# A change to a kernel

A Trainium2 kernel in raw Bass. Each change is traced through the code before it is run; then its result is given, and at the end why.

## The inputs

From the reference program:

~~~python
kernel_name = 'mk_gnn_ffn_d1_gnn_r8_d13a0a'
~~~

The reference program's inputs, by name, type and shape:

~~~text
x: float32 [6250, 256]
src: int32 [206250]
dst: int32 [206250]
edge_type_8: int32 [206250]
node_type_5: int32 [6250]
L0_gnn_basis0: float32 [4, 256, 256]
L0_gnn_comp0: float32 [8, 4]
L0_gnn_root0: float32 [256, 256]
L0_gnn_bias0: float32 [256]
L0_gnn_basis1: float32 [4, 256, 256]
L0_gnn_comp1: float32 [8, 4]
L0_gnn_root1: float32 [256, 256]
L0_gnn_bias1: float32 [256]
L0_gnn_lin_w: float32 [5, 256, 256]
L0_gnn_lin_b: float32 [5, 256]
L0_ffn_gamma: float32 [256]
L0_ffn_beta: float32 [256]
L0_ffn_Wr: float32 [256, 8]
L0_ffn_br: float32 [8]
L0_ffn_W1: float32 [8, 256, 512]
L0_ffn_b1: float32 [8, 512]
L0_ffn_W2: float32 [8, 512, 256]
L0_ffn_b2: float32 [8, 256]
~~~

## The kernel

This version passes the check below. Parts that the changes do not touch are left out, as marked.

~~~python
from contextlib import ExitStack
import math
import concourse.bass as bass
from concourse import mybir
ALU = mybir.AluOpType
ACT = mybir.ActivationFunctionType
AX = mybir.AxisListType
F32 = mybir.dt.float32
BF16 = mybir.dt.bfloat16
I32 = mybir.dt.int32
U32 = mybir.dt.uint32
P = 128
N, D, E, R, NBASIS, TYPES = 6250, 256, 206250, 8, 4, 5
EXPERTS, HID = 8, 512
EPS = 1e-5
HALVES = D // P
HCH = HID // P
BD = 64
SLOTS = BD * R
BLOCKS = -(-N // BD)
PAIRS = -(-N // P)
NPAD = PAIRS * P
LAST = N - (PAIRS - 1) * P
MEAN = E / N
START = 1
RUN = 3
TILES = 18
CAP = TILES * P
EROWS, ECOLS = 125, E // 125
EWINDOWS = E // CAP + 2
PADLEN, PADROWS = EWINDOWS * CAP - E, 6
PADKEY = float(BLOCKS * SLOTS)
GROUP = 7
GROUPS = PAIRS // GROUP
PARTS = 3
MROWS = BLOCKS * SLOTS + 2 * P
MCOLS = D + 1
def tile_windows():
    out = []
    for k in range(TILES):
        a, b = P * k / MEAN, (P * k + P - 1) / MEAN
        spread = 4.5 * math.sqrt(MEAN - 1) / MEAN
        out.append((max(0, math.floor(a - spread * math.sqrt(a) - 0.5)),
                    min(BD, math.ceil(b + spread * math.sqrt(b) + 0.5) + 1)))
    return out
WIN = tile_windows()
HOT_AT = [R * sum(hi - lo for lo, hi in WIN[:k]) for k in range(TILES + 1)]
HOT_MAX = R * max(hi - lo for lo, hi in WIN)
class Chain:
    def __init__(self, eng, sem):
        self.eng, self.sem, self.base, self.n = eng, sem, 0, 0
    def begin(self, base):
        self.base, self.n = base, 0
    def link(self, ins):
        self.n += 1
        ins.then_inc(self.sem, 1)
        self.eng.wait_ge(self.sem, self.base + self.n)
def build(nc, x, src, dst, etype, ntype, basis0, comp0, root0, bias0, basis1, comp1, root1, bias1,
          lin_w, lin_b, gamma, beta, Wr, br, W1, b1, W2, b2, out):
    with ExitStack() as ctx:
        def sb(name, shape, dt):
            return ctx.enter_context(nc.sbuf_tensor(name, shape, dt))
        def sem(name):
            return ctx.enter_context(nc.semaphore(name))
        def dram(name, shape, dt):
            return nc.dram_tensor(name, shape, dt, kind="Internal").ap()
        key_d = dram("key_d", (EWINDOWS * CAP,), F32)
        src_d = dram("src_d", (EWINDOWS * CAP,), F32)
        table = [dram("table0", (NPAD, PARTS * D), BF16), dram("table1", (NPAD, PARTS * D), BF16)]
        idx_d = dram("idx_d", (P, BLOCKS, TILES), I32)
        rel_d = dram("rel_d", (P, BLOCKS, TILES), F32)
        inv_d = dram("inv_d", (BLOCKS, SLOTS), F32)
        featT = sb("featT", [P, HALVES, NPAD], F32)
        slot = sb("slot", [P, TILES, PARTS * D], BF16)
        wrel = sb("wrel", [P, R, HALVES, D], F32)
        scaled = sb("scaled", [P, HALVES, R, P], F32)
        basis = scaled[:, :, :, :].rearrange("p a r n -> p (a r n)").rearrange(
            "p (b k e) -> p b k e", b=NBASIS, k=HALVES)
        ffn_w = sb("ffn_w", [P, HALVES * EXPERTS * HID + EXPERTS * HCH * D], F32)
        w1_sb = ffn_w[:, 0:HALVES * EXPERTS * HID].rearrange("p (e k h) -> p e k h", e=EXPERTS, k=HALVES)
        w2_sb = ffn_w[:, HALVES * EXPERTS * HID:].rearrange("p (e c d) -> p e c d", e=EXPERTS, c=HCH)
        linw_sb = sb("linw_sb", [P, TYPES, HALVES, D], F32)
        root_sb = sb("root_sb", [P, HALVES, D], F32)
        wr_sb = sb("wr_sb", [P, HALVES, EXPERTS], F32)
# ... lines 85 to 92 left out
        ident = sb("ident", [P, P], F32)
        ones_b = sb("ones_b", [P, P], BF16)
        ones_f = sb("ones_f", [P, P], F32)
# ... lines 96 to 115 left out
        idle = sb("idle", [P, 1], F32)
# ... lines 117 to 126 left out
        o = sb("o", [P, D], F32)
        def carve(t, at, n):
            return t[:, at:at + n]
        GW = GROUP * D
        xg = [carve(ffn_w, i * GW, GW).rearrange("p (t d) -> p t d", t=GROUP) for i in range(2)]
# ... lines 132 to 141 left out
        early = slot[:, :, :].rearrange("p t d -> p (t d)").bitcast(F32)
# ... lines 143 to 149 left out
        rel_all = hot[:, :, :].rearrange("p a c -> p (a c)").bitcast(F32)[:, 0:BLOCKS * TILES].rearrange(
            "p (b t) -> p b t", t=TILES)
        padt = [inv[0:PADROWS, :, :].rearrange("p a c -> p (a c)")[:, 0:PADLEN // PADROWS],
                act[0:PADROWS, :, :, :].rearrange("p a c n -> p (a c n)")[:, 0:PADLEN // PADROWS]]
        limit_col = sb("limit_col", [P, 1], F32)
        limit_row = x1[:, 0:BLOCKS]
        before = x1[:, P:P + BLOCKS]
        found = sb("found", [P, 4], F32)
        row_i = sb("row_i", [P, 1], I32)
        start_i = sb("start_i", [P, 1], I32)
        bank = [ctx.enter_context(nc.psum_tensor(f"bank{i}", [P, 512], F32)) for i in range(8)]
        S = bank[0:2]
        T, T2, C = bank[2], bank[3], bank[4]
        HP = bank[4:6]
        YP = bank[6:8]
        raw_in = [sem(f"raw_in{i}") for i in range(3)]
        s_const = sem("s_const")
        weights_in = sem("weights_in")
        basis_in = [sem(f"basis_in{i}") for i in range(2)]
        ffn_in = sem("ffn_in")
# ... lines 170 to 172 left out
        s_count = sem("s_count")
        row_ready = sem("row_ready")
        rows_in = sem("rows_in")
        start_ready = sem("start_ready")
        win_in = sem("win_in")
        win_rel = sem("win_rel")
        win_T = sem("win_T")
        win_copied = sem("win_copied")
        tables_ready = sem("tables_ready")
        tables_out = sem("tables_out")
        pool_waited = sem("pool_waited")
        s_dve = sem("s_dve")
        s_wrel = sem("s_wrel")
        xg_in = [sem(f"xg_in{i}") for i in range(2)]
        g_stat = sem("g_stat")
        g_norm = sem("g_norm")
        g_var = sem("g_var")
        g_std = sem("g_std")
        ln_var = sem("ln_var")
        ln_std = sem("ln_std")
        margin_done = sem("margin_done")
# ... lines 194 to 200 left out
        g_out = [sem(f"g_out{i}") for i in range(2)]
        idx_in = [sem(f"idx_in{i}") for i in range(2)]
        gathered = [sem(f"gathered{k}") for k in range(TILES)]
        used = {k: sem(f"used{k}") for k in range(RUN - 1, TILES, RUN)}
        hot_ready = sem("hot_ready")
        sc_ready = sem("sc_ready")
# ... lines 207 to 214 left out
        parts_out = sem("parts_out")
# ... lines 216 to 228 left out
        wfT_done = sem("wfT_done")
        h_ps = sem("h_ps")
        h_act = sem("h_act")
        y_ps = sem("y_ps")
        y_acc = sem("y_acc")
        b2_ps = sem("b2_ps")
        o_done = sem("o_done")
        out_done = sem("out_done")
        N_WEIGHTS = 12
        def summed(eng, G, h, back=0):
            eng.wait_ge(used[TILES - 1], G * 2 + (START + h + 1 - back))
        block = ctx.enter_context(nc.Block())
        x_g = x[0:(GROUPS - 1) * GROUP * P, :].rearrange("(g t p) d -> g p t d", t=GROUP, p=P)
        tab_g = table[0].rearrange("(g t p) d -> g p t d", t=GROUP, p=P)
        tab_p = table[1].rearrange("(g p) d -> g p d", p=P)
        inv_p = inv_d.rearrange("(g a) s -> g a s", a=2)
        @block.sync
        def _(sp):
            for q in (relu_done, rest_done, o_done, mid_done, lo_done, znT_done, lin_acc, *used.values()):
                sp.sem_inc(q, START)
            for i, a in enumerate((dst, etype, src)):
                sp.dma_start(raw[:, i, :], a.rearrange("(p c) -> p c", p=EROWS)).then_inc(raw_in[i], 16)
            def load_group(i, g):
                if not isinstance(g, int) or g >= 2:
                    sp.wait_ge(g_norm, g - 1)
                if isinstance(g, int) and g == GROUPS - 1:
                    base = g * GROUP * P
                    sp.dma_start(xg[i][:, 0:GROUP - 1, :], x[base:base + (GROUP - 1) * P, :].rearrange(
                        "(t p) d -> p t d", p=P)).then_inc(xg_in[i], 16)
                    sp.dma_start(xg[i][0:LAST, GROUP - 1, :], x[N - LAST:N, :]).then_inc(xg_in[i], 16)
                else:
                    src_ap = x_g[g] if isinstance(g, int) else x_g[bass.ds(g, 1), :, :, :].rearrange(
                        "a p t d -> (a p) t d")
                    sp.dma_start(xg[i], src_ap).then_inc(xg_in[i], 16)
            load_group(0, 0)
            load_group(1, 1)
# ... lines 265 to 284 left out
            def store_group(i, g):
                sp.wait_ge(g_hi, g + 1)
                sp.wait_ge(g_mid, g + 1)
                sp.wait_ge(g_lo, g + 1)
                dst_ap = tab_g[g] if isinstance(g, int) else tab_g[bass.ds(g, 1), :, :, :].rearrange(
                    "a p t d -> (a p) t d")
                sp.dma_start(dst_ap, gparts[i].rearrange("p t q d -> p t (q d)")).then_inc(g_out[i], 16)
            with sp.Fori(0, (GROUPS - 1) // 2 - 1) as g2:
                for i in range(2):
                    store_group(i, g2 * 2 + i)
                    load_group(i, g2 * 2 + i + 2)
            store_group(0, GROUPS - 3)
            load_group(0, GROUPS - 1)
            store_group(1, GROUPS - 2)
            store_group(0, GROUPS - 1)
            sp.wait_ge(tables_ready, 1)
            sp.dma_start(idx_d, idx_all[:, :, :]).then_inc(tables_out, 16)
            sp.dma_start(rel_d, rel_all).then_inc(tables_out, 16)
            sp.wait_ge(tables_out, 32)
            def load_edges(h, G, p):
                summed(sp, G, h, back=2)
                b = p * 2 + h
                cut = bass.ds(b, 1)
                sp.dma_start(idx[:, h, :], idx_d[:, cut, :].rearrange("p a t -> p (a t)")).then_inc(idx_in[h], 16)
                sp.dma_start(rel[:, h, :], rel_d[:, cut, :].rearrange("p a t -> p (a t)")).then_inc(idx_in[h], 16)
            def store_inv(p):
                sp.wait_ge(sc_ready, p * 2 + 2)
                sp.dma_start(inv_p[bass.ds(p, 1), :, :], inv[0:1, :, :]).then_inc(inv_out, 16)
            for h in range(2):
                load_edges(h, 0, 0)
            with sp.Fori(1, PAIRS) as p:
                for h in range(2):
                    load_edges(h, p, p)
                store_inv(p - 1)
            store_inv(PAIRS - 1)
            for i in range(2):
                sp.wait_ge(g_out[i], 16 * (4 - i))
            sp.wait_ge(g_Tc, GROUPS)
            sp.dma_start(w1_sb.rearrange("p e k h -> p (e k) h"),
# ... lines 324 to 332 left out
            def load_inv(h, G, p):
                sp.wait_ge(sc_ready, (G * 2 + h) - 1)
                sp.dma_start(inv[:, h, :], inv_p[bass.ds(p, 1), h, :].rearrange(
                    "a s -> (a s)").partition_broadcast(P)).then_inc(inv_in[h], 16)
            def load_nodes(p, n=P):
                sp.wait_ge(lin_acc, START + 6 * p)
                at = bass.ds(p * P, n)
                sp.dma_start(xcur[0:n, :], x[at, :]).then_inc(node_in, 16)
                sp.dma_start(ntcol[0:n, :], ntype[at].rearrange("(p a) -> p a", a=1)).then_inc(node_in, 16)
                sp.dma_start(ntrow[:, 0:n], ntype[at].partition_broadcast(TYPES)).then_inc(node_in, 16)
            for h in range(2):
                load_edges(h, PAIRS, 0)
                load_inv(h, PAIRS, 0)
            with sp.Fori(1, PAIRS) as p:
                for h in range(2):
                    load_edges(h, p + PAIRS, p)
                    load_inv(h, p + PAIRS, p)
                load_nodes(p - 1)
            load_nodes(PAIRS - 1, LAST)
            sp.wait_ge(out_done, 16 * PAIRS)
        @block.gpsimd
        def _(gp):
            def plain():
                gp.sem_inc(pool_waited, 1)
            gp.memset(padt[0], PADKEY)
            gp.memset(padt[1], 0.0).then_inc(s_const, 1)
# ... lines 359 to 369 left out
            gp.iota(pid[:, :], [[0, 1]], base=0, channel_multiplier=1, allow_small_or_imprecise_dtypes=True)
            gp.memset(ident[:, :], 0.0).then_inc(s_const, 1)
            gp.wait_ge(s_const, 2)
            gp.affine_select(out=ident[:, :], in_=ident[:, :], compare_op=ALU.not_equal, fill=1.0, base=0,
                             pattern=[[-1, P]], channel_multiplier=1).then_inc(s_const, 1)
            gp.wait_ge(row_ready, 1)
            gp.wait_ge(edges_out, 64)
            gp.indirect_dma_start(out=rows, out_offset=None, in_=key_d[0:E].rearrange("(p c) -> p c", c=ECOLS),
                                  in_offset=bass.IndirectOffsetOnAxis(ap=row_i[0:BLOCKS, 0:1], axis=0)).then_inc(rows_in, 16)
            gp.wait_ge(start_ready, 1)
            for i, a in enumerate((key_d, src_d)):
                gp.indirect_dma_start(out=win[:, i, :], out_offset=None,
                                      in_=a.rearrange("(p c) -> p c", c=CAP),
                                      in_offset=bass.IndirectOffsetOnAxis(ap=start_i[0:BLOCKS, 0:1], axis=1)).then_inc(win_in, 16)
            def mid(i, g):
                gp.wait_ge(g_rest, g + 1)
                gp.wait_ge(g_out[i], 16 * ((g - i) // 2) if isinstance(g, int) else 8 * (g - i))
                gp.tensor_copy(gparts[i][:, :, 1, :], grest).then_inc(g_mid, 1)
            mid(0, 0)
            mid(1, 1)
            with gp.Fori(1, (GROUPS - 1) // 2) as g2:
                for i in range(2):
                    gp.wait_ge(g_rest, g2 * 2 + i + 1)
                    gp.wait_ge(g_out[i], g2 * 16)
                    plain()
                    gp.tensor_copy(gparts[i][:, :, 1, :], grest).then_inc(g_mid, 1)
            mid(0, GROUPS - 1)
            def gathers(layer, G):
                blocks = [gp.snap(G * 2 + (START + h)) for h in range(2)]
                for h in range(2):
                    n = blocks[h]
                    gp.wait_ge(idx_in[h], G * 32 + 32)
                    for k in range(TILES):
                        if k % RUN == 0:
                            gp.wait_ge(used[k + RUN - 1], n)
                            plain()
                        gp.indirect_dma_start(out=slot[:, k, :], out_offset=None, in_=table[layer],
                                              in_offset=bass.IndirectOffsetOnAxis(ap=idx[:, h, k:k + 1], axis=0)).then_inc(gathered[k], 16)
            for i in range(2):
                gp.wait_ge(g_out[i], 16 * (4 - i))
            with gp.Fori(0, PAIRS) as p:
                gathers(0, p)
            gp.wait_ge(parts_out, 16 * PAIRS)
            with gp.Fori(PAIRS, 2 * PAIRS) as p:
                gathers(1, p)
        @block.scalar
        def _(act_):
            sc = nc.scalar
            def norm_group(i, g):
                act_.wait_ge(g_var, g + 1)
                sc.activation(gvar[:, :], gvar[:, :], ACT.Sqrt, bias=eps_col[:, :]).then_inc(g_std, 1)
                act_.wait_ge(g_stat, g + 1)
                if not isinstance(g, int) or g >= 2:
                    act_.wait_ge(g_Tc, g - 1)
# ... lines 424 to 429 left out
                if not isinstance(g, int) or g >= 2:
                    act_.wait_ge(g_out[i], 8 * (g - i))
                sc.activation(gparts[i][:, :, 0, :], xn[i], ACT.Copy).then_inc(g_hi, 1)
                for j in range(4):
# ... lines 434 to 446 left out
            act_.wait_ge(weights_in, 16 * N_WEIGHTS)
            def relu(layer, G, p):
                act_.wait_ge(tr_done, G + 1)
                if layer == 0:
                    act_.wait_ge(hT_done, p)
                    act_.wait_ge(feat_saved, p)
                for k in range(HALVES):
                    last = sc.activation(hcur[:, k, :], T[:, k * P:(k + 1) * P], ACT.Relu,
                                         bias=bias_sb[layer][:, k:k + 1])
                last.then_inc(relu_done, 1)
            def publish(p):
                act_.wait_ge(hT_done, p + 1)
                act_.wait_ge(parts_out, p * 16)
                sc.activation(parts[:, 0, :], T2[:, 0:D], ACT.Copy).then_inc(hi_done, 1)
                act_.wait_ge(rest_done, START + p + 1)
                sc.activation(parts[:, 1, :], rest[:, :], ACT.Copy).then_inc(mid_done, 1)
                act_.wait_ge(lo_done, START + p + 1)
                act_.wait_ge(mid_done, START + p + 1)
                act_.dma_start(tab_p[bass.ds(p, 1), :, :].rearrange("a p d -> (a p) d"),
                               parts[:, :, :].rearrange("p q d -> p (q d)")).then_inc(parts_out, 16)
            relu(0, 0, 0)
            publish(0)
# ... lines 469 to 471 left out
            def dense(p, n=P):
# ... lines 473 to 484 left out
                for e in range(EXPERTS):
# ... lines 486 to 492 left out
                    if e == 4:
                        act_.wait_ge(wfT_ps, p + 1)
                        sc.activation(wfT[:, :], T2[0:EXPERTS, 256:256 + P], ACT.Copy).then_inc(wfT_done, 1)
                act_.wait_ge(o_done, START + p + 1)
                act_.dma_start(out[bass.ds(p * P, n), :], o[0:n, :]).then_inc(out_done, 16)
            dense(0)
            with act_.Fori(1, PAIRS - 1) as p:
                dense(p)
            dense(PAIRS - 1, LAST)
            act_.wait_ge(out_done, 16 * PAIRS)
        @block.vector
        def _(dve):
            v = nc.vector
            ch = Chain(dve, s_dve)
            def plain():
                v.memset(idle[:, :], 0.0)
            dve.wait_ge(s_const, 3)
            for i in range(3):
                dve.wait_ge(raw_in[i], 16)
            v.scalar_tensor_tensor(out=edge_f[:, 0, :], in0=raw[:, 0, :], scalar=float(R), in1=raw[:, 1, :],
                                   op0=ALU.mult, op1=ALU.add).then_inc(edges_f, 1)
            v.tensor_copy(edge_f[:, 1, :], raw[:, 2, :]).then_inc(edges_f, 1)
            dve.wait_ge(edges_f, 2)
            v.tensor_scalar(before[0:EROWS, :], limit_row[0:EROWS, :], edge_f[:, 0, 0:1], None,
                            ALU.is_gt).then_inc(s_before, 1)
            dve.wait_ge(s_count, 1)
            B = slice(0, BLOCKS)
            ch.link(v.tensor_scalar(found[B, 0:1], T[B, 0:1], -1.0, 0.0, ALU.add, ALU.max))
            v.tensor_copy(row_i[B, :], found[B, 0:1]).then_inc(row_ready, 1)
            dve.wait_ge(rows_in, 16)
            ch.link(v.tensor_scalar(rows, rows, limit_col[B, 0:1], None, ALU.is_lt))
            ch.link(v.tensor_reduce(found[B, 1:2], rows, AX.X, ALU.add))
            ch.link(v.scalar_tensor_tensor(out=found[B, 2:3], in0=found[B, 0:1], scalar=float(ECOLS),
                                           in1=found[B, 1:2], op0=ALU.mult, op1=ALU.add))
            v.tensor_copy(start_i[B, :], found[B, 2:3]).then_inc(start_ready, 1)
            def group(i, g):
                dve.wait_ge(xg_in[i], 8 * (g - i) + 16 + (16 if isinstance(g, int) and g == GROUPS - 1 else 0))
# ... lines 530 to 541 left out
                v.scalar_tensor_tensor(out=gshift[:, i, :], in0=gmv[:, :, 0], scalar=-1.0,
                                       in1=grstd[:, i, :], op0=ALU.mult, op1=ALU.mult).then_inc(g_stat, 1)
                dve.wait_ge(g_hi, g + 1)
                dve.wait_ge(g_mid, g)
                dve.wait_ge(g_lo, g)
                v.tensor_tensor(grest, xn[i], gparts[i][:, :, 0, :], ALU.subtract).then_inc(g_rest, 1)
                dve.wait_ge(g_mid, g + 1)
                v.tensor_tensor(gparts[i][:, :, 2, :], grest, gparts[i][:, :, 1, :],
                                ALU.subtract).then_inc(g_lo, 1)
            GL = 3
            ch0 = ch.n
# ... lines 553 to 562 left out
            v.tensor_scalar(win[:, 0, :], win[:, 0, :], limit_col[B, 0:1], None,
                            ALU.subtract).then_inc(win_rel, 1)
            for j in range(TILES // 2):
                dve.wait_ge(win_T, j + 1)
                for a in range(2):
                    k = 2 * j + a
                    pb = bank[4 + j % 2][:, a * 256:a * 256 + BLOCKS]
                    pi = bank[4 + j % 2][:, a * 256 + P:a * 256 + P + BLOCKS]
                    v.tensor_scalar(rel_all[:, :, k], pb, float(-R * WIN[k][0]), None, ALU.add)
                    last = v.tensor_copy(idx_all[:, :, k], pi)
                last.then_inc(win_copied, 1)
            dve.wait_ge(win_copied, TILES // 2)
            v.memset(found[:, 3:4], 0.0).then_inc(tables_ready, 1)
            def relations(layer):
                dve.wait_ge(basis_in[layer], 16 * (layer + 1))
                for b in range(NBASIS):
                    for r in range(R):
                        s = comp_sb[layer][:, r * NBASIS + b:r * NBASIS + b + 1]
                        if b == 0:
                            last = v.tensor_scalar(wrel[:, r, :, :], basis[:, b, :, :], s, None, ALU.mult)
                        else:
                            last = v.scalar_tensor_tensor(out=wrel[:, r, :, :], in0=basis[:, b, :, :], scalar=s,
                                                          in1=wrel[:, r, :, :], op0=ALU.mult, op1=ALU.add)
                    ch.link(last) if b < NBASIS - 1 else last.then_inc(s_wrel, 1)
            def one_hots(h, G):
                dve.wait_ge(idx_in[h], G * 32 + 32)
                summed(dve, G, h, back=2)
                for k in range(TILES):
                    w = HOT_AT[k + 1] - HOT_AT[k]
                    last = v.tensor_scalar(hot[:, h, HOT_AT[k]:HOT_AT[k + 1]], iota_b[:, 0:w],
                                           rel[:, h, k:k + 1], None, ALU.is_equal)
                last.then_inc(hot_ready, 1)
            def scale(layer, h, G, p):
                summed(dve, G, h)
                iv = inv[:, h, :]
# ... lines 598 to 604 left out
                for k in range(HALVES):
                    last = v.tensor_tensor(
                        scaled[:, k, :, h * BD:(h + 1) * BD].rearrange("p r n -> p n r"),
                        S[k][:, :].rearrange("p (n r) -> p n r", r=R),
                        iv.rearrange("p (n r) -> p n r", r=R), ALU.mult)
                last.then_inc(sc_ready, 1)
            def save(p):
                dve.wait_ge(relu_done, START + p + 1)
                v.tensor_copy(featT[:, :, bass.ds(p * P, P)], hcur[:, :, :]).then_inc(feat_saved, 1)
                dve.wait_ge(hi_done, p + 1)
                dve.wait_ge(mid_done, START + p)
                dve.wait_ge(lo_done, START + p)
                v.tensor_tensor(rest[:, :], T2[:, 0:D], parts[:, 0, :], ALU.subtract).then_inc(rest_done, 1)
                dve.wait_ge(mid_done, START + p + 1)
                v.tensor_tensor(parts[:, 2, :], rest[:, :], parts[:, 1, :], ALU.subtract).then_inc(lo_done, 1)
            def layer_norm(dst_, src_, count):
                plain()
                ch.link(v.bn_stats(stats[:, :], src_))
                plain()
                v.bn_aggr(mv[:, :], stats[:, :]).then_inc(ln_var, 1)
                dve.wait_ge(ln_std, count)
                ch.link(v.reciprocal(rstd[:, :], std[:, :]))
                return v.tensor_scalar(dst_, src_, mv[:, 0:1], rstd[:, 0:1], ALU.subtract, ALU.mult)
            def typed(p):
                dve.wait_ge(node_in, p * 48 + 48)
                v.tensor_scalar(tmask[:, :], iota8[:, 0:TYPES], ntcol[:, 0:1], None, ALU.is_equal)
                v.tensor_scalar(tmaskT[:, :], ntrow[:, :], pid[0:TYPES, 0:1], None,
                                ALU.is_equal).then_inc(mask_done, 1)
                dve.wait_ge(mask_done, p + 1)
                dve.wait_ge(o_done, START + p)
                for j in range(TYPES + 1):
# ... lines 636 to 638 left out
                    v.scalar_tensor_tensor(out=x1[:, :], in0=YP[j % 2][:, 0:D], scalar=s, in1=acc[:, :],
                                           op0=ALU.mult, op1=ALU.add).then_inc(lin_acc, 1)
                    dve.wait_ge(lin_acc, START + p * 6 + j + 1)
                dve.wait_ge(znT_done, START + p)
                ch.link(layer_norm(zn[:, :], x1[:, :], p * 2 + 1))
                layer_norm(zn[:, :], zn[:, :], p * 2 + 2).then_inc(zn_done, 1)
            def route(p):
# ... lines 646 to 652 left out
                v.tensor_copy(topf[:, :], topi[:, 0:2])
                v.tensor_tensor(soft[:, 0:1], top[:, 0:1], top[:, 1:2], ALU.subtract).then_inc(margin_done, 1)
                dve.wait_ge(tanh_done, p + 1)
                v.tensor_scalar(soft[:, 2:3], soft[:, 1:2], 0.5, 0.5, ALU.mult, ALU.add)
                ch.link(v.tensor_scalar(soft[:, 3:4], soft[:, 1:2], -0.5, 0.5, ALU.mult, ALU.add))
                v.tensor_scalar(wfull[:, 0, :], iota8[:, :], topf[:, 0:1], soft[:, 2:3], ALU.is_equal, ALU.mult)
                ch.link(v.tensor_scalar(wfull[:, 1, :], iota8[:, :], topf[:, 1:2], soft[:, 3:4],
                                        ALU.is_equal, ALU.mult))
                v.tensor_tensor(wfull[:, 0, :], wfull[:, 0, :], wfull[:, 1, :], ALU.add).then_inc(wf_done, 1)
                dve.wait_ge(wf_done, p + 1)
            def mix(p):
                for e in range(EXPERTS):
                    dve.wait_ge(y_ps, p * EXPERTS + e + 1)
                    acc = x1 if e == 0 else o
                    v.scalar_tensor_tensor(out=o[:, :], in0=YP[e % 2][:, 0:D], scalar=wfull[:, 0, e:e + 1],
                                           in1=acc[:, :], op0=ALU.mult, op1=ALU.add).then_inc(y_acc, 1)
                    dve.wait_ge(y_acc, p * EXPERTS + e + 1)
                dve.wait_ge(b2_ps, p + 1)
                v.tensor_tensor(o[:, :], o[:, :], T[:, 0:D], ALU.add).then_inc(o_done, 1)
            def layer_steps(layer):
                g0 = layer * PAIRS
                one_hots(0, g0)
                one_hots(1, g0)
                scale(layer, 0, g0, 0)
                one_hots(0, g0 + 1)
                scale(layer, 1, g0, 0)
                one_hots(1, g0 + 1)
                base = ch.base + ch.n
                def body(p, more=True):
                    G = p + g0
                    scale(layer, 0, G, p)
                    if more:
                        one_hots(0, G + 1)
                    if layer == 0:
                        scale(layer, 1, G, p)
                        if more:
                            one_hots(1, G + 1)
                        save(p - 1)
                    else:
                        typed(p - 1)
                        scale(layer, 1, G, p)
                        if more:
                            one_hots(1, G + 1)
                        route(p - 1)
                        mix(p - 1)
                per = 4 if layer == 0 else 5 + 4
                with dve.Fori(1, PAIRS - 1) as p:
                    ch.begin(p * per + (base - per))
                    body(p)
                    assert ch.n == per, ch.n
                ch.begin(base + per * (PAIRS - 2))
                body(PAIRS - 1, more=False)
                if layer == 0:
                    save(PAIRS - 1)
                else:
                    typed(PAIRS - 1)
                    route(PAIRS - 1)
                    mix(PAIRS - 1)
            dve.wait_ge(weights_in, 16 * N_WEIGHTS)
            dve.wait_ge(tables_out, 32)
            relations(0)
            layer_steps(0)
            relations(1)
            layer_steps(1)
        @block.tensor
        def _(pe):
            t = nc.tensor
            pe.wait_ge(s_const, 3)
            pe.wait_ge(s_before, 1)
            t.matmul(T[0:BLOCKS, 0:1], before[0:EROWS, :], ones_f[0:EROWS, 0:1], start=True,
                     stop=True).then_inc(s_count, 1)
            def turn_group(i, g):
                pe.wait_ge(g_norm, g + 1)
                pe.wait_ge(g_Tc, g)
                for j in range(4):
                    n = min(4, 2 * GROUP - 4 * j) // 2
                    for k in range(HALVES):
                        for a in range(n):
                            last = t.transpose(bank[j][:, (k * n + a) * P:(k * n + a + 1) * P],
                                               xn[i][:, 2 * j + a, k * P:(k + 1) * P], ident[:, :])
                    last.then_inc(g_T, 1)
# ... lines 734 to 741 left out
            for j in range(TILES // 2):
                if j >= 2:
                    pe.wait_ge(win_copied, j - 1)
                for a in range(2):
                    k = 2 * j + a
                    t.transpose(bank[4 + j % 2][:, a * 256:a * 256 + BLOCKS], win[:, 0, k * P:(k + 1) * P],
                                ident[0:BLOCKS, 0:BLOCKS])
                    last = t.transpose(bank[4 + j % 2][:, a * 256 + P:a * 256 + P + BLOCKS],
                                       win[:, 1, k * P:(k + 1) * P], ident[0:BLOCKS, 0:BLOCKS])
                last.then_inc(win_T, 1)
            pe.wait_ge(win_copied, TILES // 2)
            def aggregate(layer, h, G):
                pe.wait_ge(hot_ready, G * 2 + h + 1)
                pe.wait_ge(sc_ready, G * 2 + h)
                full = pe.snap(G * 32 + (h * 16 + 16)) if not isinstance(G, int) else G * 32 + h * 16 + 16
                for k in range(TILES):
                    lo, hi = WIN[k]
                    oh = hot[:, h, HOT_AT[k]:HOT_AT[k + 1]]
                    pe.wait_ge(gathered[k], full)
                    if layer == 0:
                        t.matmul(C[:, R * lo:R * hi], ones_b[:, :], oh, start=(k == 0), stop=(k == TILES - 1),
                                 skip_group_check=True)
                    for f in range(HALVES):
                        for q in range(PARTS):
                            last = t.matmul(S[f][:, R * lo:R * hi],
                                            slot[:, k, q * D + f * P:q * D + (f + 1) * P], oh,
                                            start=(k == 0 and q == 0), stop=(k == TILES - 1 and q == PARTS - 1),
                                            skip_group_check=True)
                    if k % RUN == RUN - 1:
                        last.then_inc(used[k], 1)
            def transform(layer, G, p):
                pe.wait_ge(sc_ready, G * 2 + 2)
                if layer == 0:
                    pe.wait_ge(relu_done, START + p)
                else:
                    pe.wait_ge(o_done, START + p)
                for o_ in range(HALVES):
                    n = 0
                    for k in range(HALVES):
                        t.matmul(T[:, o_ * P:(o_ + 1) * P], root_sb[:, k, o_ * P:(o_ + 1) * P],
                                 featT[:, k, bass.ds(p * P, P)], start=(k == 0), stop=False)
                        for r in range(R):
                            n += 1
                            last = t.matmul(T[:, o_ * P:(o_ + 1) * P], wrel[:, r, k, o_ * P:(o_ + 1) * P],
                                            scaled[:, k, r, :], start=False, stop=(n == R * HALVES))
                last.then_inc(tr_done, 1)
            def turn(p):
                pe.wait_ge(relu_done, START + p + 1)
                pe.wait_ge(rest_done, START + p)
                for k in range(HALVES):
                    last = t.transpose(T2[:, k * P:(k + 1) * P], hcur[:, k, :], ident[:, :])
                last.then_inc(hT_done, 1)
            def typed(p):
                pe.wait_ge(relu_done, START + p + (PAIRS + 1))
                pe.wait_ge(mask_done, p + 1)
                for j in range(TYPES + 1):
                    if j >= 2:
                        pe.wait_ge(lin_acc, START + p * 6 + (j - 1))
                    Y = YP[j % 2][:, 0:D]
# ... lines 801 to 806 left out
            def experts(p):
# ... lines 808 to 812 left out
                for k in range(HALVES):
                    t.matmul(T[:, 0:EXPERTS], xnT[:, k, :], wr_sb[:, k, :], start=(k == 0), stop=False)
                t.matmul(T[:, 0:EXPERTS], ones_f[0:1, :], br_sb[:, :], start=False, stop=True).then_inc(lg_done, 1)
                def up(e):
                    if e >= 2:
                        pe.wait_ge(h_act, p * EXPERTS + (e - 1))
                    for c in range(HCH):
                        for k in range(HALVES):
                            last = t.matmul(HP[e % 2][:, c * P:(c + 1) * P], w1_sb[:, e, k, c * P:(c + 1) * P],
                                            xnT[:, k, :], start=(k == 0), stop=(k == HALVES - 1))
                    last.then_inc(h_ps, 1)
                def down(e):
                    pe.wait_ge(h_act, p * EXPERTS + (e + 1))
                    if e >= 2:
                        pe.wait_ge(y_acc, p * EXPERTS + (e - 1))
                    else:
                        pe.wait_ge(lin_acc, START + p * 6 + 6)
                    for c in range(HCH):
                        last = t.matmul(YP[e % 2][:, 0:D], act[:, e % 2, c, :], w2_sb[:, e, c, :],
                                        start=(c == 0), stop=(c == HCH - 1))
                    last.then_inc(y_ps, 1)
                up(0)
                up(1)
                for e in range(EXPERTS):
                    down(e)
                    if e + 2 < EXPERTS:
                        up(e + 2)
                    if e == 1:
                        pe.wait_ge(wf_done, p + 1)
                        t.transpose(T2[0:EXPERTS, 256:256 + P], wfull[:, 0, :], ident[:, :]).then_inc(wfT_ps, 1)
                    if e == 5:
                        pe.wait_ge(wfT_done, p + 1)
                        t.matmul(T[:, 0:D], wfT[:, :], b2_sb[:, :], start=True, stop=True).then_inc(b2_ps, 1)
            pe.wait_ge(g_Tc, GROUPS)
            pe.wait_ge(weights_in, 16 * N_WEIGHTS)
            aggregate(0, 0, 0)
            aggregate(0, 1, 0)
            pe.wait_ge(s_wrel, 1)
            with pe.Fori(1, PAIRS) as p:
                aggregate(0, 0, p)
                transform(0, p - 1, p - 1)
                aggregate(0, 1, p)
                turn(p - 1)
            transform(0, PAIRS - 1, PAIRS - 1)
            turn(PAIRS - 1)
            aggregate(1, 0, PAIRS)
            aggregate(1, 1, PAIRS)
            pe.wait_ge(s_wrel, 2)
            pe.wait_ge(basis_in[1], 32)
            pe.wait_ge(ffn_in, 48)
            pe.wait_ge(feat_saved, PAIRS)
            with pe.Fori(1, PAIRS) as p:
                aggregate(1, 0, p + PAIRS)
                transform(1, p + (PAIRS - 1), p - 1)
                typed(p - 1)
# ... lines 868 to 872 left out
_INS = ['x', 'src', 'dst', 'edge_type_8', 'node_type_5', 'L0_gnn_basis0', 'L0_gnn_comp0', 'L0_gnn_root0',
# ... lines 874 to 876 left out
def kernel(**inputs):
# ... lines 878 to 883 left out
    for name in _INS:
        a = _np.ascontiguousarray(inputs[name])
        arrays[f"in_{name}_dram"] = a
        args.append(nc.dram_tensor(f"in_{name}_dram", a.shape, _mybir.dt.from_np(a.dtype), kind="ExternalInput").ap())
    args.append(nc.dram_tensor("out_0_dram", (N, D), _mybir.dt.float32, kind="ExternalOutput").ap())
# ... lines 889 to 892 left out
~~~

## The check

Each version is built for the chip and then run in the instruction-level simulator with its race detector on. The run must end, and the outputs must be finite and agree with the reference within bounds. A version can fail by a data race, a semaphore race, a deadlock, NaN or inf, wrong values, a read of memory that it has not written, or a refusal by the build. The simulator fills memory that was never written with NaN and refuses most reads of bytes that still belong to an earlier tile.

## Change 1, to the kernel above

~~~diff
--- before.py
+++ after.py
@@ -33,7 +33,10 @@
 GROUP = 7
 GROUPS = PAIRS // GROUP
 PARTS = 3
-MROWS = BLOCKS * SLOTS + 2 * P
+MROWS = (BLOCKS + 1) * SLOTS
+SPARE = BLOCKS * SLOTS + P
+STEPS = -(-E // P)
+QUADS = SLOTS // P
 MCOLS = D + 1
 def tile_windows():
     out = []
@@ -70,6 +73,7 @@
         idx_d = dram("idx_d", (P, BLOCKS, TILES), I32)
         rel_d = dram("rel_d", (P, BLOCKS, TILES), F32)
         inv_d = dram("inv_d", (BLOCKS, SLOTS), F32)
+        sums_d = dram("sums_d", (MROWS, MCOLS), F32)
         featT = sb("featT", [P, HALVES, NPAD], F32)
         slot = sb("slot", [P, TILES, PARTS * D], BF16)
         wrel = sb("wrel", [P, R, HALVES, D], F32)
@@ -157,6 +161,22 @@
         found = sb("found", [P, 4], F32)
         row_i = sb("row_i", [P, 1], I32)
         start_i = sb("start_i", [P, 1], I32)
+        MW = QUADS * MCOLS
+        sums_sb = [carve(early, i * MW, MW).rearrange("p (q c) -> p q c", q=QUADS) for i in range(2)]
+        zeros = carve(early, 2 * MW, MW)
+        g_rows = carve(early, 3 * MW, PARTS * D // 2).bitcast(BF16)
+        g_sum = carve(early, 3 * MW + 384, MCOLS)
+        same = carve(early, 3 * MW + 648, P // 2).bitcast(BF16)
+        below = carve(early, 3 * MW + 712, P)
+        before_me = carve(early, 3 * MW + 840, P)
+        g_key = carve(early, 3 * MW + 968, 1)
+        g_srcf = carve(early, 3 * MW + 969, 1)
+        g_src = carve(early, 3 * MW + 970, 1).bitcast(I32)
+        g_dest = carve(early, 3 * MW + 971, 1).bitcast(I32)
+        g_tmp = carve(early, 3 * MW + 972, 3)
+        spare_row = carve(early, 3 * MW + 975, 1)
+        in_window = xg[0].rearrange("p t d -> p (t d)")[:, 0:BLOCKS * TILES].rearrange("p (b t) -> p b t", t=TILES)
+        general_i = sb("general_i", [1, 1], I32)
         bank = [ctx.enter_context(nc.psum_tensor(f"bank{i}", [P, 512], F32)) for i in range(8)]
         S = bank[0:2]
         T, T2, C = bank[2], bank[3], bank[4]
@@ -179,6 +199,8 @@
         win_T = sem("win_T")
         win_copied = sem("win_copied")
         tables_ready = sem("tables_ready")
+        same_ready = sem("same_ready")
+        s_general = sem("s_general")
         tables_out = sem("tables_out")
         pool_waited = sem("pool_waited")
         s_dve = sem("s_dve")
@@ -235,8 +257,26 @@
         o_done = sem("o_done")
         out_done = sem("out_done")
         N_WEIGHTS = 12
+        matched = sem("matched")
+        matched_sum = sem("matched_sum")
+        general_known = sem("general_known")
+        zeros_made = sem("zeros_made")
+        below_made = sem("below_made")
+        sums_cleared = sem("sums_cleared")
+        edge_in = sem("edge_in")
+        edge_idx = sem("edge_idx")
+        key_row = sem("key_row")
+        dest_ready = sem("dest_ready")
+        edge_rows = sem("edge_rows")
+        edge_sum = sem("edge_sum")
+        edge_sum_out = sem("edge_sum_out")
+        added = sem("added")
+        sums_in = [sem(f"sums_in{i}") for i in range(2)]
         def summed(eng, G, h, back=0):
             eng.wait_ge(used[TILES - 1], G * 2 + (START + h + 1 - back))
+        def is_general(eng):
+            eng.wait_ge(general_known, 1)
+            return eng.value_load(general_i[0:1, 0:1], min_val=0, max_val=1)
         block = ctx.enter_context(nc.Block())
         x_g = x[0:(GROUPS - 1) * GROUP * P, :].rearrange("(g t p) d -> g p t d", t=GROUP, p=P)
         tab_g = table[0].rearrange("(g t p) d -> g p t d", t=GROUP, p=P)
@@ -301,15 +341,37 @@
             sp.dma_start(idx_d, idx_all[:, :, :]).then_inc(tables_out, 16)
             sp.dma_start(rel_d, rel_all).then_inc(tables_out, 16)
             sp.wait_ge(tables_out, 32)
+            general = is_general(sp)
             def load_edges(h, G, p):
                 summed(sp, G, h, back=2)
                 b = p * 2 + h
+                with sp.If(general):
+                    sp.dma_start(sums_sb[h], sums_d[bass.ds(b * SLOTS, SLOTS), :].rearrange(
+                        "(q p) c -> p q c", p=P)).then_inc(sums_in[h], 16)
+                with sp.Else():
+                    load_tables(h, b)
+            def general_sums(layer):
+                sp.wait_ge(zeros_made, layer + 1)
+                with sp.Fori(layer * (BLOCKS + 1), (layer + 1) * (BLOCKS + 1)) as b:
+                    at = b - layer * (BLOCKS + 1)
+                    sp.dma_start(sums_d[bass.ds(at * SLOTS, SLOTS), :].rearrange("(p q) c -> p (q c)", p=P),
+                                 zeros).then_inc(sums_cleared, 16)
+                    sp.wait_ge(sums_cleared, b * 16 + 16)
+                with sp.Fori(0, STEPS) as i:
+                    for v, a in ((g_key, key_d), (g_srcf, src_d)):
+                        sp.dma_start(v, a[bass.ds(i * P, P)].rearrange("(p a) -> p a", a=1)).then_inc(edge_in, 16)
+                    sp.wait_ge(added, i * 16 + (layer * STEPS * 16 + 16))
+            def load_tables(h, b):
                 cut = bass.ds(b, 1)
                 sp.dma_start(idx[:, h, :], idx_d[:, cut, :].rearrange("p a t -> p (a t)")).then_inc(idx_in[h], 16)
                 sp.dma_start(rel[:, h, :], rel_d[:, cut, :].rearrange("p a t -> p (a t)")).then_inc(idx_in[h], 16)
             def store_inv(p):
                 sp.wait_ge(sc_ready, p * 2 + 2)
                 sp.dma_start(inv_p[bass.ds(p, 1), :, :], inv[0:1, :, :]).then_inc(inv_out, 16)
+            with sp.If(general):
+                for i in range(2):
+                    sp.wait_ge(g_out[i], 16 * (4 - i))
+                general_sums(0)
             for h in range(2):
                 load_edges(h, 0, 0)
             with sp.Fori(1, PAIRS) as p:
@@ -340,6 +402,9 @@
                 sp.dma_start(xcur[0:n, :], x[at, :]).then_inc(node_in, 16)
                 sp.dma_start(ntcol[0:n, :], ntype[at].rearrange("(p a) -> p a", a=1)).then_inc(node_in, 16)
                 sp.dma_start(ntrow[:, 0:n], ntype[at].partition_broadcast(TYPES)).then_inc(node_in, 16)
+            with sp.If(general):
+                sp.wait_ge(parts_out, 16 * PAIRS)
+                general_sums(1)
             for h in range(2):
                 load_edges(h, PAIRS, 0)
                 load_inv(h, PAIRS, 0)
@@ -405,13 +470,41 @@
                             plain()
                         gp.indirect_dma_start(out=slot[:, k, :], out_offset=None, in_=table[layer],
                                               in_offset=bass.IndirectOffsetOnAxis(ap=idx[:, h, k:k + 1], axis=0)).then_inc(gathered[k], 16)
+            def general_sums(layer):
+                gp.memset(zeros, 0.0)
+                gp.memset(below, 0.0).then_inc(zeros_made, 1)
+                gp.wait_ge(zeros_made, layer + 1)
+                gp.iota(spare_row, [[0, 1]], base=SPARE, channel_multiplier=1,
+                        allow_small_or_imprecise_dtypes=True)
+                gp.affine_select(out=below, in_=below, compare_op=ALU.is_ge, fill=1.0, base=0,
+                                 pattern=[[1, P]], channel_multiplier=-1).then_inc(below_made, 1)
+                with gp.Fori(0, STEPS) as i:
+                    n = i + layer * STEPS
+                    gp.wait_ge(edge_idx, n + 1)
+                    plain()
+                    gp.indirect_dma_start(out=g_rows, out_offset=None, in_=table[layer],
+                                          in_offset=bass.IndirectOffsetOnAxis(ap=g_src, axis=0)).then_inc(edge_rows, 16)
+                    gp.wait_ge(dest_ready, n + 1)
+                    plain()
+                    gp.wait_ge(edge_sum_out, n + 1)
+                    plain()
+                    gp.indirect_dma_start(out=sums_d, out_offset=bass.IndirectOffsetOnAxis(ap=g_dest, axis=0),
+                                          in_=g_sum, in_offset=None, compute_op=ALU.add).then_inc(added, 16)
+                    gp.wait_ge(added, n * 16 + 16)
+                    plain()
             for i in range(2):
                 gp.wait_ge(g_out[i], 16 * (4 - i))
-            with gp.Fori(0, PAIRS) as p:
-                gathers(0, p)
-            gp.wait_ge(parts_out, 16 * PAIRS)
-            with gp.Fori(PAIRS, 2 * PAIRS) as p:
-                gathers(1, p)
+            general = is_general(gp)
+            with gp.If(general):
+                general_sums(0)
+                gp.wait_ge(parts_out, 16 * PAIRS)
+                general_sums(1)
+            with gp.Else():
+                with gp.Fori(0, PAIRS) as p:
+                    gathers(0, p)
+                gp.wait_ge(parts_out, 16 * PAIRS)
+                with gp.Fori(PAIRS, 2 * PAIRS) as p:
+                    gathers(1, p)
         @block.scalar
         def _(act_):
             sc = nc.scalar
@@ -504,6 +597,7 @@
         def _(dve):
             v = nc.vector
             ch = Chain(dve, s_dve)
+            chg = Chain(dve, s_general)
             def plain():
                 v.memset(idle[:, :], 0.0)
             dve.wait_ge(s_const, 3)
@@ -572,7 +666,37 @@
                     last = v.tensor_copy(idx_all[:, :, k], pi)
                 last.then_inc(win_copied, 1)
             dve.wait_ge(win_copied, TILES // 2)
-            v.memset(found[:, 3:4], 0.0).then_inc(tables_ready, 1)
+            ch.begin(ch.base + ch.n)
+            ch.link(v.tensor_scalar(in_window, rel_all, 0.0, None, ALU.is_ge))
+            for k in range(TILES):
+                last = v.scalar_tensor_tensor(out=in_window[:, :, k], in0=rel_all[:, :, k],
+                                              scalar=float(HOT_AT[k + 1] - HOT_AT[k]), in1=in_window[:, :, k],
+                                              op0=ALU.is_lt, op1=ALU.mult)
+            ch.link(last)
+            v.tensor_reduce(found[:, 3:4], in_window, AX.XY, ALU.add).then_inc(matched, 1)
+            dve.wait_ge(matched_sum, 1)
+            v.tensor_scalar(general_i[:, :], T[0:1, 1:2], float(E), None, ALU.is_lt).then_inc(general_known, 1)
+            v.memset(idle[:, :], 0.0).then_inc(tables_ready, 1)
+            general = is_general(dve)
+            def general_sums(layer):
+                dve.wait_ge(below_made, layer + 1)
+                with dve.Fori(0, STEPS) as i:
+                    n = i + layer * STEPS
+                    chg.begin(n * 3)
+                    dve.wait_ge(edge_in, n * 32 + 32)
+                    v.tensor_copy(g_src, g_srcf).then_inc(edge_idx, 1)
+                    dve.wait_ge(key_row, n + 1)
+                    chg.link(v.tensor_scalar(same, T[:, 0:P], g_key, None, ALU.is_equal))
+                    chg.link(v.tensor_tensor(before_me, same, below, ALU.mult))
+                    v.tensor_reduce(g_tmp[:, 0:1], before_me, AX.X, ALU.add).then_inc(same_ready, 1)
+                    dve.wait_ge(same_ready, n + 1)
+                    v.tensor_scalar(g_tmp[:, 1:2], g_tmp[:, 0:1], 0.5, None, ALU.is_lt)
+                    chg.link(v.tensor_tensor(g_tmp[:, 2:3], g_key, spare_row, ALU.subtract))
+                    v.scalar_tensor_tensor(out=g_dest, in0=g_tmp[:, 2:3], scalar=g_tmp[:, 1:2], in1=spare_row,
+                                           op0=ALU.mult, op1=ALU.add).then_inc(dest_ready, 1)
+                    dve.wait_ge(edge_sum, n + 1)
+                    v.tensor_copy(g_sum, T2[:, 0:MCOLS]).then_inc(edge_sum_out, 1)
+                    assert chg.n == 3
             def relations(layer):
                 dve.wait_ge(basis_in[layer], 16 * (layer + 1))
                 for b in range(NBASIS):
@@ -585,6 +709,11 @@
                                                           in1=wrel[:, r, :, :], op0=ALU.mult, op1=ALU.add)
                     ch.link(last) if b < NBASIS - 1 else last.then_inc(s_wrel, 1)
             def one_hots(h, G):
+                with dve.If(general):
+                    pass
+                with dve.Else():
+                    one_hots_fast(h, G)
+            def one_hots_fast(h, G):
                 dve.wait_ge(idx_in[h], G * 32 + 32)
                 summed(dve, G, h, back=2)
                 for k in range(TILES):
@@ -710,8 +839,12 @@
                     mix(PAIRS - 1)
             dve.wait_ge(weights_in, 16 * N_WEIGHTS)
             dve.wait_ge(tables_out, 32)
+            with dve.If(general):
+                general_sums(0)
             relations(0)
             layer_steps(0)
+            with dve.If(general):
+                general_sums(1)
             relations(1)
             layer_steps(1)
         @block.tensor
@@ -750,9 +883,38 @@
                                        win[:, 1, k * P:(k + 1) * P], ident[0:BLOCKS, 0:BLOCKS])
                 last.then_inc(win_T, 1)
             pe.wait_ge(win_copied, TILES // 2)
+            pe.wait_ge(matched, 1)
+            t.matmul(T[0:1, 1:2], found[:, 3:4], ones_f[:, 0:1], start=True, stop=True).then_inc(matched_sum, 1)
+            general = is_general(pe)
+            def general_sums(layer):
+                with pe.Fori(0, STEPS) as i:
+                    n = i + layer * STEPS
+                    pe.wait_ge(edge_in, n * 32 + 32)
+                    t.matmul(T[:, 0:P], g_key.broadcast_to([P, P]), ident[:, :], start=True,
+                             stop=True).then_inc(key_row, 1)
+                    pe.wait_ge(same_ready, n + 1)
+                    pe.wait_ge(edge_rows, n * 16 + 16)
+                    t.matmul(T2[:, D:MCOLS], same, ones_b[:, 0:1], start=True, stop=True)
+                    for q in range(PARTS):
+                        last = t.matmul(T2[:, 0:D], same, g_rows[:, q * D:(q + 1) * D], start=(q == 0),
+                                        stop=(q == PARTS - 1))
+                    last.then_inc(edge_sum, 1)
             def aggregate(layer, h, G):
+                pe.wait_ge(sc_ready, G * 2 + h)
+                with pe.If(general):
+                    pe.wait_ge(sums_in[h], G * 16 + 16)
+                    for q in range(QUADS):
+                        at = slice(q * P, (q + 1) * P)
+                        if layer == 0:
+                            t.matmul(C[:, at], sums_sb[h][:, q, D:MCOLS].broadcast_to([P, P]), ident[:, :],
+                                     start=True, stop=True)
+                        for f in range(HALVES):
+                            last = t.transpose(S[f][:, at], sums_sb[h][:, q, f * P:(f + 1) * P], ident[:, :])
+                    last.then_inc(used[TILES - 1], 1)
+                with pe.Else():
+                    aggregate_fast(layer, h, G)
+            def aggregate_fast(layer, h, G):
                 pe.wait_ge(hot_ready, G * 2 + h + 1)
-                pe.wait_ge(sc_ready, G * 2 + h)
                 full = pe.snap(G * 32 + (h * 16 + 16)) if not isinstance(G, int) else G * 32 + h * 16 + 16
                 for k in range(TILES):
                     lo, hi = WIN[k]
@@ -845,6 +1007,8 @@
                         t.matmul(T[:, 0:D], wfT[:, :], b2_sb[:, :], start=True, stop=True).then_inc(b2_ps, 1)
             pe.wait_ge(g_Tc, GROUPS)
             pe.wait_ge(weights_in, 16 * N_WEIGHTS)
+            with pe.If(general):
+                general_sums(0)
             aggregate(0, 0, 0)
             aggregate(0, 1, 0)
             pe.wait_ge(s_wrel, 1)
@@ -855,6 +1019,8 @@
                 turn(p - 1)
             transform(0, PAIRS - 1, PAIRS - 1)
             turn(PAIRS - 1)
+            with pe.If(general):
+                general_sums(1)
             aggregate(1, 0, PAIRS)
             aggregate(1, 1, PAIRS)
             pe.wait_ge(s_wrel, 2)
~~~

### Trace

**Step 1. Hunks in order.**
- Constants: `MROWS` = 99·512 = 50688, `SPARE` = 50304, `STEPS` = 1612, `QUADS` = 4.
- DRAM `sums_d` (50688, 257).
- Views carved from `early` (sums, zeros, per-edge columns), `in_window` over `xg[0]`, and new SBUF `general_i`.
- New semaphores and the helper `is_general`.
- Sync: `load_edges` branches; `general_sums`; `load_tables`.
- GpSimd: `general_sums`; the gathers move under an `Else`.
- Vector: coverage count into `found[:, 3:4]`; read of `T[0:1, 1:2]`; write of `general_i`; `tables_ready` moves to a memset of `idle`; `one_hots` branches.
- Tensor: a matmul into `T[0:1, 1:2]` (bank 2) after the window transposes; `general_sums`; `aggregate` branches and its `sc_ready` wait moves first.

**Step 2. Do the carved views fit?** `early` has 18·768/2 = 6912 fp32 columns. MW = 4·257 = 1028, so 3·MW = 3084. `g_rows` is 3084 to 3468, `g_sum` 3468 to 3725, `same` 3732 to 3796, `below` 3796 to 3924, `before_me` 3924 to 4052, single columns to 4060. No overlap, all inside. `in_window` needs 98·18 = 1764 columns and `xg[0]` has 7·256 = 1792. Fits.

**Step 3. Which branch runs?** `rel_all` is key minus block limit minus `R*WIN[k][0]`. It is counted when it is at least 0 and below `HOT_AT[k + 1] - HOT_AT[k]`. An edge of an earlier block gives a negative value. A later block gives at least 512 − 8·lo, while the width is at most 8·(64 − lo), so it is not counted. Pad key 50176 in block 97 has offset 50176 − 49664 = 512, also out. An edge inside its window counts once, and sums up to 206250 are exact in fp32. With all edges covered, `is_lt` against `float(E)` gives 0 and the `Else` branches run, as the former kernel assumed.

**Step 4. The coverage count on Vector.** Does the chain counter stay right? `ch.begin(ch.base + ch.n)` followed by two links adds two, and `layer_steps` takes `base = ch.base + ch.n` later, so the two stay equal. The first link orders the `is_ge` result before the 18 column operations. The second waits for the last of them before `tensor_reduce`. Every column of `rel_all` was written and `win_copied` was waited for. Operands are SBUF fp32 views, legal for Vector. Closed.

**Step 5. `in_window` over `xg[0]`.** Who used those bytes last? Group 6 uses `xg[0]`: Scalar normalises it into `xn[0]`, and Vector's `dve.wait_ge(g_hi, g + 1)` is met by a copy of that `xn[0]`, later on Scalar. The exact normalising lines are left out, but the copy reads their result. Afterwards Sync loads `w1_sb` into the same bytes, behind `sp.wait_ge(tables_ready, 1)`, whose increment follows `matched` and `matched_sum`. Closed by those lines.

**Step 6. Does the handshake cycle?** Vector increments `matched`; Tensor waits for it, runs its matmul and increments `matched_sum`; Vector waits for that, writes `general_i` and increments `general_known`. Sync reads after `tables_ready`, GpSimd after its `g_out` waits (64 and 48), Tensor after its matmul. Group 6 is stored before Sync reaches `tables_ready`, so GpSimd's wait is met. No cycle.

**Step 7. The new PSUM write: who last used bank 2?** The line is `t.matmul(T[0:1, 1:2], found[:, 3:4], ones_f[:, 0:1], start=True, stop=True)`, and `T` is `bank[2]`. `turn_group` transposes into `bank[j]` for j = 0 to 3, so j = 2 fills bank 2 on all 128 partitions. Scalar evacuates these banks in `norm_group`'s `for j in range(4):`, which comes after the `g_hi` copy; `g_Tc` reports the group as copied.

First trips: turn 0 passes `pe.wait_ge(g_Tc, 0)`; turn 1 waits for 1, so bank 2 is free again. Turn 3 waits for 3. The last, turn 6, waits for 6, which covers group 5 only. Group 6's evacuation is covered only by `g_Tc` ≥ 7.

**Step 8. Is there a `g_Tc` ≥ 7 wait before the matmul?** The printed one on Tensor is `pe.wait_ge(g_Tc, GROUPS)`, and it stands after the new matmul, after the definitions, just before `weights_in`. Formerly this was sound: between turn 6 and that wait Tensor wrote only `bank[4 + j % 2]`, banks 4 and 5. The new matmul is the first write into banks 0 to 3 there.

**Step 9. Does another path carry the order?** The matmul waits for `matched`. Vector reaches that after group 6, whose Scalar waits are on `g_norm`, `g_std` and `g_hi`; the increments it waits for there precede group 6's four evacuations on Scalar. Vector then exchanges only `win_T` and `win_copied` with Tensor. `win_rel` comes from Vector itself. `g_lo` and `g_mid` come from Vector and GpSimd. None of these depends on the later Scalar copy out of bank 2. Sync's `g_Tc` wait comes after `tables_ready`, which lies behind the matmul. Lines 734 to 741, 530 to 541 and 553 to 562 are left out and are not guessed at; the printed later wait is the one that guards this handover.

So Scalar's read of bank 2 for group 6 and Tensor's write into bank 2, quadrant 0, have no printed order. The write lands in column 1, which holds transposed data, so even the bytes coincide. The Trainium skill's PSUM page says accesses by two engines to one bank and quadrant must be guarded by a semaphore. Nine window rounds make real overlap unlikely in time, but elapsed time is not an order.

**Step 10. After the matmul.** Vector reads `T[0:1, 1:2]` after `matched_sum`, and Tensor proceeds only after `general_known`. The later use of T begins with `start=True`. Closed.

**Step 11. Remaining fast path.** `aggregate` waits for `sc_ready` before `hot_ready`: for (h, G) = (0, 0) it wants 0, for (1, 0) 1, at the last pair of layer 1 2·97 + 1 = 195. These are the same values as before, only earlier, and `scale` does not depend on the later aggregate. `used[TILES - 1]` rises once per block in either branch. `load_tables` issues the same two transfers to `idx_in[h]`. The gathers keep their `parts_out` wait. Closed.

**Step 12. The branch not taken.** It must still build. Matmul operands pair fp32 with fp32 (`g_key`, `ident`) and bf16 with bf16 (`same`, `g_rows`). The accumulating indirect transfer is issued on GpSimd, where the skill's DMA page permits accumulate. Destinations reach at most 50304 + 127 = 50431 < 50688. No refusal is evident.

**Step 13. Weighing.** Values on the fast path stay those of the former kernel, and no deadlock was found. The fault that stands is the write to bank 2 ahead of `pe.wait_ge(g_Tc, GROUPS)`. It concerns executed code on every input, before either layer starts. The forecast is a data race on PSUM bank 2 between Scalar's last evacuation and the coverage matmul; the doubt is whether an unprinted line already holds that wait.

Verdict before the run: it fails with a data race (chance of passing: 36 in 100).

### Result

The version failed with a data race.

~~~text
PsumBankConflict: PSUM bank conflict (core 0): PE WRITE(bank2) and the earlier Activation READ(bank2) both use PSUM bank 2, partitions 0-31, and nothing orders them: the earlier instruction is Activation instruction #117 and engine PE is only synchronized with Activation instructions through #111.
Prior Instruction I-1166 : ACT Activation out=[dt.float32@featT_set+12160:[[12544, 128], [1, 256]]] in=[dt.float32@bank2_set+256:[[512, 128], [1, 256]], 0, 1, 0] func=ActivationFunctionType.Copy 
Current Instruction I-2862 :  PE Matmult wait:S[matched]>=1 out=[dt.float32@bank2_set+1:[[512, 1], [1, 1]]] in=[dt.float32@ones_f_set:[[128, 128], [1, 1]], dt.float32@found_set+3:[[4, 128], [1, 1]]] start_tensor_calc=True stop_tensor_calc=True tile_size=(128, 32) tile_position=(0, 0)  update:S[matched_sum]++1
~~~

## Trying a fix

Steps 7 to 9 found this: I-2862 is the coverage matmul writing bank2. I-1166 is Scalar's group 6 copy to featT offset 12160 (6272 + 46·128), instruction #117, beyond the #111 Tensor has seen. `g_Tc` must reach `GROUPS` before that matmul; later writes to `T` stand behind it.

~~~diff
--- before.py
+++ after.py
@@ -885,4 +885,5 @@
             pe.wait_ge(win_copied, TILES // 2)
             pe.wait_ge(matched, 1)
+            pe.wait_ge(g_Tc, GROUPS)
             t.matmul(T[0:1, 1:2], found[:, 3:4], ones_f[:, 0:1], start=True, stop=True).then_inc(matched_sum, 1)
             general = is_general(pe)
~~~

The kernel already waits for `g_Tc` at `GROUPS` before its layer work; the same wait now also stands ahead of the first new write to bank 2. Group 6's evacuation needs only transposes Tensor issued earlier, so no cycle forms, and no count or space changes. The remaining risk is a second fault in the new branches, the register load of `general_i` or the reuse of `xg[0]`, which the early stop may have hidden. Chance of passing: 85 in 100.

The patched version passed the check.

The pass confirms that `pe.wait_ge(g_Tc, GROUPS)` ahead of the coverage matmul cures the fault; the patched version was not run on a chip. The forecast's claim that no cycle forms rests partly on Scalar lines that are left out, and the run bears it out. What is given up is overlap of this matmul with group 6's copies. Writing the count to bank 4, behind `win_copied`, would also keep the matmul off the bank that Scalar reads.

## Why change 1 failed

Two engines that use one PSUM bank and quadrant need an order between them, whichever columns they touch. The rule comes from the check's message and the Trainium skill's PSUM page. Before the change, the window transposes used banks 4 and 5, and Tensor awaited `g_Tc` at `GROUPS` before it wrote bank 2 again. On a chip an overlap would raise the collision error and could corrupt the data read.

The trace in hindsight. The forecast of a data race was right, and steps 7 to 9 decided it. The message settles the doubt about an unprinted wait, and the pass of the patched version confirms which wait was missing.

Step 7 rested partly on left-out lines, since Scalar's copies after `for j in range(4):` are not printed; the message shows one. That copy reads bank 2 from column 256, the k = 1 transposes. Column 1, which step 9 speaks of, belongs to the k = 0 transposes, so the reported pair touches disjoint columns, and the check still refuses it.

To carry over. When a change adds a PSUM access ahead of an existing wait, check the last accesses, reads and writes, of that bank and quadrant by every other engine, and whether the wait that covers them still comes first; disjoint columns of one bank and quadrant do not help.
